# A change to a kernel

A Trainium2 kernel in raw Bass. Each change is traced through the code before it is run; then its result is given, and at the end why.

## The inputs

From the reference program:

~~~python
kernel_name = 'mk_recurrent_d1_jaxref_r8_ce7b84'
~~~

The reference program's inputs, by name, type and shape:

~~~text
L0_attn_x: float32 [8, 512, 128]
L0_attn_A: float32 [64, 64]
L0_attn_dt_A: float32 []
L0_attn_B_w: float32 [64, 128]
L0_attn_B_b: float32 [64]
L0_attn_C_w: float32 [64, 128]
L0_attn_C_b: float32 [64]
L0_attn_D_w: float32 [128, 64]
L0_attn_D_b: float32 [128]
L0_attn_conv_w: float32 [128, 1, 3]
L0_attn_conv_b: float32 [128]
L0_attn_gate_w: float32 [256, 128]
L0_attn_gate_b: float32 [256]
L0_attn_ln_in_g: float32 [128]
L0_attn_ln_in_b: float32 [128]
L0_attn_ln_st_g: float32 [64]
L0_attn_ln_st_b: float32 [64]
L0_ffn_ln_gamma: float32 [128]
L0_ffn_ln_beta: float32 [128]
L0_ffn_abel_w: float32 [128, 128]
L0_ffn_abel_b: float32 [128]
L0_ffn_moe_gate_w: float32 [128, 8]
L0_ffn_moe_gate_b: float32 [8]
L0_ffn_ew1: float32 [8, 128, 256]
L0_ffn_eb1: float32 [8, 256]
L0_ffn_ew2: float32 [8, 256, 128]
L0_ffn_eb2: float32 [8, 128]
L0_ffn_gens: float32 [3, 128, 128]
L0_ffn_gc_w: float32 [256, 1]
L0_ffn_gc_b: float32 [1]
~~~

## The kernel

This version passes the check below. Parts that the changes do not touch are left out, as marked.

~~~python
from contextlib import ExitStack
import concourse.bass as bass
from concourse import mybir
ALU = mybir.AluOpType
ACT = mybir.ActivationFunctionType
AX_X = mybir.AxisListType.X
F32 = mybir.dt.float32
BF16 = mybir.dt.bfloat16
I32 = mybir.dt.int32
P = 128
EPS = 1e-5
SCALE_STEPS = 5
TAYLOR = 10
UNROLL = 8
ROWS = 128
HALVES = 2
SEG = 16
ROUNDS = 5
RECORDS = 5
OUT_PLACES = 5
FIRST_STEP = 12
MAGIC_ROUNDS = 2
TOLERANCE = 1e-5
ROOT_TOLERANCE = 4e-4
NEWTON_ROUNDS = 2
ds = bass.ds
ROOT_SCALE = 0.375 ** 0.5
ROOT_MAGIC = float(0x5F3759DF - 3051435)
ROOT_LINEAR = -1.25 / ROOT_SCALE
ROOT_CONST = 1.875
MAGIC_LINEAR = -1.2512444 / ROOT_SCALE
MAGIC_CONST = 1.87624543
def build(nc, I, out):
    NB, T, H = I["L0_attn_x"].shape
    S = I["L0_attn_A"].shape[0]
    E, _, F = I["L0_ffn_ew1"].shape
    NROT = I["L0_ffn_gens"].shape[0]
    K = F // P
    SUB = T // P
    NS = NB * SUB
    L = T // SEG
    W = P + 1
    RECORD = F + K * W + K + (W + 1) // 2
    Q = NS // HALVES
    HALF_TILES = Q * P * 2 // ROWS + E - 1
    HALF_ROWS = HALF_TILES * ROWS
    TILES = HALVES * HALF_TILES
    RW = P + 1
    JUNK = HALF_ROWS + 1
    CHUNK = 3
# ... lines 51 to 53 left out
    with ExitStack() as ctx:
        sems = {}
        def sem(name):
            if name not in sems:
                sems[name] = ctx.enter_context(nc.semaphore(name))
            return sems[name]
        def sb(name, shape, dt=F32):
            return ctx.enter_context(nc.sbuf_tensor(name, shape, dt))
        banks = [ctx.enter_context(nc.psum_tensor(f"bank{i}", [P, 512], F32)) for i in range(8)]
# ... lines 63 to 67 left out
        earlier = sb("earlier", [P, P])
# ... lines 69 to 125 left out
        def fields(record):
            return (record[:, 0:F], [record[:, F + k * W:F + (k + 1) * W] for k in range(K)], record[:, F + K * W:F + K * W + K], record[:, F + K * W + K:].bitcast(BF16)[:, 0:W])
# ... lines 128 to 132 left out
        eb2_parts = nc.dram_tensor("eb2_parts", (E, 3, (W + 1) // 2), F32).ap()
# ... lines 134 to 140 left out
        X = sb("X", [P, NS, P])
# ... lines 142 to 149 left out
        CT = xaT[:, :, 0:2 * P].rearrange("p b (m n) -> p b m n", n=P)
# ... lines 151 to 162 left out
        XE, XT, EX, ET = (desk[:, i * 512:(i + 1) * 512].rearrange("p (m n) -> p m n", m=4) for i in range(4))
# ... lines 164 to 167 left out
        def buf(i):
            return fx[:, i * 512:(i + 1) * 512].rearrange("p (s h) -> p s h", s=SUB)
# ... lines 170 to 176 left out
        sorted_rows = [nc.dram_tensor(f"sorted_rows{h}", (HALF_ROWS, RW), F32).ap() for h in range(HALVES)]
        token_rows = [nc.dram_tensor(f"token_rows{h}", (JUNK + 2 * Q * P, W), F32).ap() for h in range(HALVES)]
        N_W = 21
# ... lines 180 to 205 left out
        def per_expert(ap):
            return ap.unsqueeze(2).broadcast_to([P, NS, E])
        def conv_tile(n):
            return xaT[:, n, :].rearrange("p (k n) -> p k n", k=SUB)
        def front_sync(sp):
            def load(dst, src, name="weights_loaded"):
                sp.dma_start(dst, src).then_inc(sem(name), 16)
            def as_col(name):
                return I[name].rearrange("(p a) -> p a", a=1)
# ... lines 215 to 259 left out
            def table(ins):
                tables[0] += 1
                ins.then_inc(sem("table"), 1)
                pool.wait_ge(sem("table"), tables[0])
            def ones_where(out, base, compare):
                table(pool.memset(out, 0.0))
                return pool.affine_select(out=out, in_=out, compare_op=compare, fill=1.0, base=base, pattern=[[-1, P]], channel_multiplier=1)
# ... lines 267 to 299 left out
            def bias_step(ins):
                bias_steps.append(ins)
                ins.then_inc(sem("bias_parts"), 1)
                pool.wait_ge(sem("bias_parts"), len(bias_steps))
            def own(i, shape):
                return ident[0:3, i:i + 1].unsqueeze(2).broadcast_to([3] + shape)
# ... lines 306 to 334 left out
        def front_tensor(pe):
            def z_transposes(n):
                pe.wait_ge(sem("z_ready"), n + 1)
                if n >= 2:
                    pe.wait_ge(sem("zT_used"), n - 1)
                for s in range(SUB):
                    t = pe.transpose(banks[7 * (n % 2)][:, s * P:(s + 1) * P], z_rows[:, n * SUB + s, :], ident[:, :])
                t.then_inc(sem("zT"), 1)
            def ew2_transposes(q):
                if q == 0:
                    pe.wait_ge(sem("ew2_loaded"), 16)
                for i in range(4):
                    t = pe.transpose(banks[3 + q][:, i * P:(i + 1) * P], ew2[:, 2 * q + i // K, i % K, :], ident[:, :])
                t.then_inc(sem("ew2_T"), 1)
            def gate_in(i):
                pe.wait_ge(sem("conv"), i + 1)
                if i < 2:
                    pe.wait_ge(sem("ew2T_copied"), i + 1)
                else:
                    pe.wait_ge(sem("gate_read"), i - 1)
                pe.matmul(banks[3 + i % 2][:, :], gate_wT[:, 1, :], xaT[:, conv_order[i], :], start=True, stop=True).then_inc(sem("gate_in"), 1)
            def tokens_product(bank, src, w, i, name):
                g = group_order[i]
                for k in range(8):
                    x = src[:, 2 * g + k // 4, (k % 4) * P:(k % 4 + 1) * P]
                    t = pe.matmul(banks[bank][:, k * S:(k + 1) * S], x, w, start=True, stop=True)
                t.then_inc(sem(name), 1)
            def B_product(i):
                pe.wait_ge(sem("gated"), min(2 * i + 3, NB))
                if i >= 2:
                    pe.wait_ge(sem("B_copied"), i - 1)
                elif i == 0:
                    pe.wait_ge(sem("ew2T_copied"), 3)
                    pe.wait_ge(sem("B_centred"), 1)
                tokens_product(5 * (1 - i % 2), gi, B_wT[:, :], i, "B_proj")
            def ew2_rotation(e):
                if e >= 2:
                    pe.wait_ge(sem("ew2r_ready"), e - 1)
                for k in range(K):
                    t = pe.matmul(banks[1 + e % 2][:, k * W:(k + 1) * W], ew2T[:, e, k, :], Rall[:, :], start=True, stop=True)
                t.then_inc(sem("ew2_rotated"), 1)
            def router(n):
                if n == 0:
                    pe.wait_ge(sem("small_loaded"), 32)
                    pe.wait_ge(sem("ew2T_copied"), 4)
                pe.wait_ge(sem("zT_used"), n + 1)
                for q in range(n * SUB, (n + 1) * SUB):
                    x = xT[:, n, (q % SUB) * P:(q % SUB + 1) * P]
                    t = pe.matmul(banks[6][:, q * E:(q + 1) * E], x, router_w[:, :], start=True, stop=True)
                t.then_inc(sem("router"), 1)
# ... lines 385 to 419 left out
            for k in range(SCALE_STEPS):
# ... lines 421 to 432 left out
                elif k == 3:
                    z_transposes(7)
                else:
                    gate_in(0)
                if k == 1:
# ... lines 438 to 485 left out
        def front_scalar(act):
# ... lines 487 to 490 left out
            def ew2_copy(q):
                act.wait_ge(sem("ew2_T"), q + 1)
                act.copy(ew2T[:, 2 * q:2 * q + 2, :, :], banks[3 + q][:, :].rearrange("p (e k f) -> p e k f", e=2, k=K)).then_inc(sem("ew2T_copied"), 1)
            def affine(n):
                act.wait_ge(sem("zT"), n + 1)
                z = banks[7 * (n % 2)][:, :]
                act.activation(xpad[:, n * SUB + 1:(n + 1) * SUB + 1, :], z.rearrange("p (k n) -> p k n", k=SUB), ACT.Identity,
                               bias=col["ln_in_b"], scale=col["ln_in_g"]).then_inc(sem("affine"), 1)
                act.activation(xT[:, n, :], z, ACT.Identity, bias=col["ln_beta"], scale=col["ln_gamma"]).then_inc(sem("zT_used"), 1)
            def conv_centre(i):
                n = conv_order[i]
                act.wait_ge(sem("affine"), n + 1)
                act.activation(conv_tile(n), xpad[:, n * SUB + 1:(n + 1) * SUB + 1, :], ACT.Identity, bias=col["conv_b"], scale=conv_w1)\
                   .then_inc(sem("conv_centre"), 1)
            def gate(i):
                act.wait_ge(sem("gate_in"), i + 1)
                act.activation(gi[:, conv_order[i], :], banks[3 + i % 2][:, :], ACT.Tanh, scale=0.5, bias=half_gate_b).then_inc(sem("gate_read"), 1)
            def rotated_copy(e):
                act.wait_ge(sem("ew2_rotated"), e + 1)
                act.copy(experts[:, e, F:F + K * W], banks[1 + e % 2][:, 0:K * W]).then_inc(sem("ew2r_ready"), 1)
# ... lines 511 to 534 left out
            for k in range(SCALE_STEPS + 1):
                if k == 0:
                    act.wait_ge(sem("exp_T"), 1)
                else:
                    act.wait_ge(sem("square_T"), k)
                act.copy(ET[:, :, :], banks[2][:, :].rearrange("p (m n) -> p m n", m=4)).then_inc(sem("squared_T"), 1)
# ... lines 541 to 577 left out
        def front_vector(dve):
            steps = {"norm_step": 0, "matrix_step": 0, "routing_step": 0}
            def step(ins, name):
                steps[name] += 1
                ins.then_inc(sem(name), 1)
                dve.wait_ge(sem(name), steps[name])
            def stats(n):
                if n % 2 == 0:
                    dve.wait_ge(sem("x_loaded"), 64)
                for s in range(SUB):
                    t = dve.bn_stats(st[:, n * SUB + s, :], X[:, n * SUB + s, :])
                t.then_inc(sem("stats"), 1)
            def z_tile(n):
                for s in range(SUB):
                    q = n * SUB + s
                    t = dve.tensor_scalar(z_rows[:, q, :], X[:, q, :], rz[:, q:q + 1], nmz[:, q:q + 1], ALU.mult, ALU.add)
                t.then_inc(sem("z_ready"), 1)
            def conv(*tiles):
                for i in tiles:
# ... lines 597 to 600 left out
                    elif n == 0:
                        dve.wait_ge(sem("edges"), 4)
                    else:
                        dve.wait_ge(sem("affine"), n + 2)
                    o = conv_tile(n)
# ... lines 606 to 613 left out
            def gated(i):
                n = conv_order[i]
                dve.wait_ge(sem("gate_read"), i + 1)
                dve.scalar_tensor_tensor(out=gi[:, n, :], in0=gi[:, n, :], scalar=1.0, in1=xaT[:, n, :], op0=ALU.add, op1=ALU.mult).then_inc(sem("gated"), 1)
            def B_copy(i):
                g = group_order[i]
                dve.wait_ge(sem("B_proj"), i + 1)
                dve.tensor_tensor(Dv[:, g * 8:g * 8 + 8, :], banks[5 * (1 - i % 2)][:, :].rearrange("p (k n) -> p k n", n=S),
                                  bias_all[:, 2, :].unsqueeze(1).broadcast_to([P, 8, S]), ALU.add).then_inc(sem("B_copied"), 1)
            def norm_statistics(part):
# ... lines 624 to 632 left out
                elif part == 1:
# ... lines 634 to 637 left out
                    dve.scalar_tensor_tensor(out=nm1, in0=mean, scalar=-1.0, in1=r1, op0=ALU.mult, op1=ALU.mult)
                else:
                    dve.wait_ge(sem("std_ready"), 2)
                    step(dve.reciprocal(rz, tmp), "norm_step")
# ... lines 642 to 661 left out
            for k in range(TAYLOR - 1, 0, -1):
# ... lines 663 to 667 left out
                elif k == 2:
                    z_tile(0)
                else:
                    z_tile(1)
                dve.wait_ge(sem("taylor_product"), TAYLOR - k)
# ... lines 673 to 678 left out
            for k in range(SCALE_STEPS):
# ... lines 680 to 683 left out
                elif k == 3:
                    z_tile(7)
                else:
                    conv(0)
                dve.wait_ge(sem("square_T"), k + 1)
# ... lines 689 to 717 left out
            def largest(logits, m, r, onehot, chosen):
                step(dve.tensor_reduce(m, logits, AX_X, ALU.max), "routing_step")
                step(dve.tensor_tensor(onehot, logits, per_expert(m), ALU.is_equal), "routing_step")
                step(dve.tensor_tensor(onehot, onehot, rank[:, :, :], ALU.mult), "routing_step")
                step(dve.tensor_reduce(r, onehot, AX_X, ALU.max), "routing_step")
                step(dve.tensor_tensor(chosen, rank[:, :, :], per_expert(r), ALU.is_equal), "routing_step")
# ... lines 724 to 788 left out
        def first_start(dve):
            dve.wait_ge(sem("drive_sum"), 1)
            dve.tensor_scalar(kept_old, banks[1][:, 0:S], 1.0 / (8 * P), None, ALU.mult).then_inc(sem("mean_drive"), 1)
            dve.wait_ge(sem("mean_drive"), 1)
            square(dve, q_now, kept_old).then_inc(sem("norm"), 1)
            dve.wait_ge(sem("norm"), 1)
            first_guess(dve, 1)
            cubic(dve, y_now, z_now, y_now, "root", 1, MAGIC_LINEAR, MAGIC_CONST)
            dve.wait_ge(sem("root"), 1)
            dve.tensor_scalar(start_now, kept_old, y_now, None, ALU.mult).then_inc(sem("state"), 1)
# ... lines 799 to 818 left out
        HALF = UNROLL // 2
        PER = L + 1
        PER0 = L - FIRST_STEP + 1
        BASE = PER0 + (ROUNDS - 1) * PER
        def turns(r):
            return PER0 + (r - 1) * PER if r else 0
        def roots_before(r):
            return PER0 + (r - 1) * L if r else 1
        psY, psS, psF = banks[0][:, 0:S], banks[0][:, S:3 * S], banks[0][0:1, 3 * S:3 * S + P]
        psN, psN2, psK = banks[0][:, S:2 * S], banks[0][:, 2 * S:3 * S], banks[0][:, 5 * S:6 * S]
        def state(r, k):
            return Wst[:, k, :] if r == ROUNDS - 1 else ring[:, k % UNROLL, :]
        def cubic(dve, out, z, y, name, count, linear=ROOT_LINEAR, const=ROOT_CONST):
            dve.scalar_tensor_tensor(out=w_now, in0=z, scalar=linear, in1=z, op0=ALU.add, op1=ALU.mult).then_inc(sem("root_w"), 1)
            dve.wait_ge(sem("root_w"), count)
            dve.scalar_tensor_tensor(out=out, in0=w_now, scalar=const, in1=y, op0=ALU.add, op1=ALU.mult).then_inc(sem(name), 1)
        def square(dve, q, prev):
            return dve.tensor_tensor_reduce(sqj[:, :], prev, prev, ROOT_SCALE / S, ROOT_SCALE * EPS, ALU.mult, ALU.add, q)
        def first_guess(dve, count):
            dve.tensor_scalar(y_now.bitcast(I32), q_now.bitcast(I32), -0.5, ROOT_MAGIC, ALU.mult, ALU.add).then_inc(sem("root_y"), 1)
            dve.wait_ge(sem("root_y"), count)
            dve.scalar_tensor_tensor(out=z_now, in0=y_now, scalar=y_now, in1=q_now, op0=ALU.mult, op1=ALU.mult).then_inc(sem("root_z"), 1)
            dve.wait_ge(sem("root_z"), count)
        def root(dve, r, k, prev):
            turn = roots_before(r) + k - (0 if r else FIRST_STEP)
            rho = Rho[:, k:k + 1]
            if r < MAGIC_ROUNDS:
# ... lines 846 to 848 left out
                cubic(dve, rho, z_now, y_now, "root", turn, MAGIC_LINEAR, MAGIC_CONST)
            else:
                z = z_all[:, k:k + 1]
                dve.tensor_tensor_reduce(sqj[:, :], prev, prev, guess_scale[:, k:k + 1], guess_eps[:, k:k + 1], ALU.mult, ALU.add, z)\
                   .then_inc(sem("norm"), 1)
                dve.wait_ge(sem("norm"), turn)
                if r < ROUNDS - NEWTON_ROUNDS:
                    cubic(dve, rho, z, rho, "root", turn)
                else:
                    dve.scalar_tensor_tensor(out=rho, in0=z, scalar=1.5, in1=rho, op0=ALU.add, op1=ALU.mult).then_inc(sem("root"), 1)
        def vector_step(dve, r, k, while_waiting):
            first = 0 if r else FIRST_STEP
            turn = turns(r) + k - first + 1
            prev = state(r, k - 1) if k > first else start_now
            dve.wait_ge(sem("state"), turn)
            dve.transpose(wT[:, :], prev).then_inc(sem("state_T"), 1)
            if k == first:
                while_waiting()
                if r == ROUNDS - 1:
                    dve.wait_ge(sem(f"scattered{HALVES - 1}"), 16 * 2 * Q)
                dve.wait_ge(sem("product"), turn)
# ... lines 870 to 877 left out
        def vector_boundary(dve, r):
# ... lines 879 to 883 left out
            dve.tensor_scalar(ends[:, :], last, Rho[:, L:L + 1], None, ALU.mult).then_inc(sem("state_T"), 1)
            if MAGIC_ROUNDS - 1 <= r < ROUNDS - 1:
                unit = ROOT_SCALE if r + 1 < ROUNDS - NEWTON_ROUNDS else -0.5
                dve.scalar_tensor_tensor(out=guess_scale[:, 1:], in0=Rho[:, 1:], scalar=unit / S, in1=Rho[:, 1:], op0=ALU.mult, op1=ALU.mult)
                dve.scalar_tensor_tensor(out=guess_eps[:, 1:], in0=Rho[:, 1:], scalar=unit * EPS, in1=Rho[:, 1:], op0=ALU.mult, op1=ALU.mult)\
                   .then_inc(sem("guess"), 1)
            dve.wait_ge(sem("product"), turn)
            if r < 2:
                dve.tensor_copy(kept_old if r == 0 else secant_y, psN2)
                if r == 1:
                    dve.tensor_copy(new_old, psN)
                dve.tensor_copy(start_now, psN).then_inc(sem("state"), 1)
            elif r < ROUNDS - 1:
                dve.wait_ge(sem("secant"), 7 * (r - 2) + 5)
                dve.tensor_tensor_reduce(sqk[:, :], secant_x, psN2, x_inverse, x_offset, ALU.mult, ALU.add, x_factor).then_inc(sem("secant"), 1)
# ... lines 899 to 903 left out
                dve.scalar_tensor_tensor(out=start_now, in0=secant_y, scalar=x_factor, in1=psN, op0=ALU.mult, op1=ALU.add).then_inc(sem("state"), 1)
            else:
                dve.tensor_tensor(gaps[:, 0:S], psN, start_now, ALU.subtract).then_inc(sem("gap"), 1)
            if MAGIC_ROUNDS - 1 <= r < ROUNDS - 1:
                dve.wait_ge(sem("guess"), r - MAGIC_ROUNDS + 2)
        def secant_part(dve, r, k):
# ... lines 910 to 932 left out
        def vector_check(dve):
            dve.tensor_scalar(gaps[:, S:S + L], z_all[:, 1:L + 1], -2.0 * TOLERANCE / ROOT_TOLERANCE, -TOLERANCE / ROOT_TOLERANCE, ALU.mult, ALU.add)\
               .then_inc(sem("gap"), 1)
            dve.memset(ends[:, :], 0.0).then_inc(sem("cleared"), 1)
            dve.wait_ge(sem("gap"), 2)
            dve.tensor_scalar(below[:, :], gaps[:, :], TOLERANCE, None, ALU.is_le).then_inc(sem("check"), 1)
            dve.wait_ge(sem("check"), 1)
            dve.scalar_tensor_tensor(out=gaps[:, :], in0=gaps[:, :], scalar=-TOLERANCE, in1=below[:, :], op0=ALU.is_ge, op1=ALU.mult).then_inc(sem("check"), 1)
            dve.wait_ge(sem("check"), 2)
            dve.tensor_reduce(close[:, 0:1], gaps[:, :], AX_X, ALU.min).then_inc(sem("close_col"), 1)
        def vector_verdict(dve):
            dve.wait_ge(sem("close_row"), 1)
            dve.tensor_reduce(close1[:, 0:1], psF, AX_X, ALU.min).then_inc(sem("check"), 1)
            dve.wait_ge(sem("check"), 3)
            dve.tensor_copy(agreed[:, :], close1[:, 0:1]).then_inc(sem("agreed"), 1)
        def tensor_step(pe, turn):
            pe.wait_ge(sem("state_T"), turn)
            pe.sem_inc(sem("tick"), 1)
            for c in range(2):
                for a in range(4):
                    q = slice(32 * a, 32 * a + 32)
                    t = pe.matmul(psY[q], wT[q, 32 * c:32 * c + 32], Mrep[q, c, :], start=(c == 0), stop=(c == 1))
            t.then_inc(sem("product"), 1)
        def tensor_boundary(pe, turn):
            pe.wait_ge(sem("state_T"), turn)
            pe.matmul(psN, shift[:, :], ends[:, :], start=True, stop=True)
            pe.matmul(psN2, shift2[:, :], ends[:, :], start=True, stop=True).then_inc(sem("product"), 1)
        def vector_round(dve, r):
            def step(turn, count, prev, u, d):
                dve.wait_ge(sem("state"), turn)
                dve.transpose(wT[:, :], prev).then_inc(sem("state_T"), 1)
                exact_root(count, prev, rs[:, u:u + 1])
                dve.wait_ge(sem("product"), turn)
                dve.scalar_tensor_tensor(out=ring[:, u, :], in0=psY, scalar=rs[:, u:u + 1], in1=d, op0=ALU.mult, op1=ALU.add)\
                   .then_inc(sem("state"), 1)
# ... lines 968 to 1014 left out
        def tensor_round(pe, r):
            with pe.Fori(0, L // UNROLL) as j:
                for u in range(UNROLL):
                    tensor_step(pe, BASE + r * PER + j * UNROLL + u + 1)
            tensor_boundary(pe, BASE + r * PER + PER)
        def pool_round(pool, r):
            with pool.Fori(0, L // UNROLL) as j:
                for h in range(2):
                    at = j * UNROLL + h * HALF
                    part = slice(h * HALF, (h + 1) * HALF)
                    pool.wait_ge(sem("state"), BASE + r * PER + j * UNROLL + (h + 1) * HALF + 1)
                    pool.tensor_copy(Wst[:, ds(at, HALF), :], ring[:, part, :]).then_inc(sem("stored"), 1)
                    pool.tensor_copy(Rho[:, ds(at, HALF)], rs[:, part]).then_inc(sem("stored"), 1)
        def fallback(eng, one_round, redo):
            eng.wait_ge(sem("agreed"), 1)
            settled = eng.value_load(agreed[0:1, 0:1], min_val=0, max_val=1)
            with eng.If(settled < 1):
                if one_round is not None:
                    with eng.Fori(0, SEG) as r:
                        one_round(eng, r)
                redo(eng)
            eng.end_ifs()
        bank_in, bank_pre, bank_side = banks[5], banks[6], banks[7]
        gates = gi.rearrange("p b (s h) -> p b s h", s=SUB)
        abel = xT.rearrange("p b (s h) -> p b s h", s=SUB)
        outb = abel
        neg_half = sb("neg_half", [P, P])
        diagonals = experts[:, :, :].rearrange("p e r -> p (e r)")[:, 0:NB // HALVES * SUB * 2 * P]\
            .rearrange("p (n s j h) -> p n s j h", n=NB // HALVES, s=SUB, j=2)
        STEPS = (L - FIRST_STEP) + (ROUNDS - 1) * L
        def round_of(t):
            r, k = divmod(t + FIRST_STEP, L)
            return r, k, t + 1 + r
        LAST = STEPS - L
        SLOTS = TILES + 3
        FIRST_SLOT = 20
        SLOT_AT = {}
# ... lines 1052 to 1055 left out
        LAST_SLOT = max(SLOT_AT)
        ABEL_AT = {0: 0, 4: 1, 8: 2, 12: 3, 16: 4, 25: 5, 43: 6, 61: 7}
        GATE_AT = {1: 0, 5: 1, 9: 2, 13: 3, 17: 4, 31: 5, 49: 6, 67: 7}
        ROWS_AT = {3: 0, 7: 1, 11: 2, 15: 3, 19: 4, 37: 5, 55: 6, 73: 7}
        C_AT = {79: 0, 85: 1, 91: 2, 97: 3, 103: 4, 109: 5, 115: 6, 121: 7}
        SCATTER_LEAD = 12
        SCATTERS_AT = {t: (2, 1, 2, 1, 2)[t % 5] for t in range(20)}
# ... lines 1063 to 1065 left out
        MIX_AT = [79, 86, 93, 100, 122, 127, 132, 137]
        VALUES_PER_STEP = 2
        SUMMED = NB // HALVES
        def hidden_bank(g):
            return banks[1 + g % 2][:, 0:F]
        def out_bank(g):
            return banks[3 + g % 2][:, 0:W]
        def record_of(g):
            return fields(record[:, g % RECORDS])
        def value_steps(n):
            return MIX_AT[n] + 5, MIX_AT[n] + 5 + (3 * SUB + VALUES_PER_STEP - 1) // VALUES_PER_STEP
        def factors_before(n):
            return 5 * min(n, SUMMED) + 4 * max(n - SUMMED, 0)
        def summed_bank(n):
            return banks[1 + n - SUMMED]
        def factors(n):
            at = gains[:, n % 2]
            return (at[:, 0:2, :].rearrange("p a s -> p (a s)").rearrange("p (s j) -> p s j", j=2), at[:, 2, :], at[:, 3, :],
                    at[:, 4:6, :].rearrange("p a s -> p (a s)").rearrange("p (s j) -> p s j", j=2), at[:, 6, :])
        def factor_part(dve, n, part):
# ... lines 1086 to 1093 left out
            elif part == 2:
                dve.wait_ge(sem("factor"), factors_before(n) + 2)
                dve.wait_ge(sem("abel_rows"), n + 1)
                dve.tensor_tensor(u, u, dot_h[:, mine], ALU.add).then_inc(sem("factor"), 1)
            elif n >= SUMMED:
                dve.wait_ge(sem("mix_tanh"), n + 1)
                dve.tensor_scalar(rest_g, th, 1.0, None, ALU.add).then_inc(sem("factor"), 1)
            else:
                dve.wait_ge(sem("mix_tanh"), n + 1)
                dve.scalar_tensor_tensor(out=a, in0=th.unsqueeze(2).broadcast_to([P, SUB, 2]), scalar=1.0, in1=weights[:, mine, :],
                                         op0=ALU.add, op1=ALU.mult).then_inc(sem("factor"), 1)
                dve.tensor_scalar(rest_g, th, -0.5, 0.5, ALU.mult, ALU.add).then_inc(sem("factor"), 1)
        def value_part(dve, n, i):
# ... lines 1107 to 1114 left out
            if part < 2:
                t = dve.scalar_tensor_tensor(out=v[:, s, :], in0=pulls[:, n % 4, s, part, 0:P], scalar=a[:, s, part:part + 1], in1=v[:, s, :],
                                             op0=ALU.mult, op1=ALU.add)
                if s == SUB - 1:
                    t.then_inc(sem("value_part"), 1)
            else:
                t = dve.scalar_tensor_tensor(out=v[:, s, :], in0=abel[:, n, s, :], scalar=rest_g[:, s:s + 1], in1=v[:, s, :],
                                             op0=ALU.mult, op1=ALU.add)
                if s == SUB - 1:
                    t.then_inc(sem("ffn"), 1)
        def base_part(dve, n):
            dve.wait_ge(sem("mix_rows"), n + 1)
            dve.tensor_tensor(values[n % 4], values[n % 4], abel[:, n], ALU.add).then_inc(sem("base"), 1)
        def summed_part(dve, n, s):
            _, _, _, _, twice_g = factors(n)
            v = values[n % 4]
            if s == 0:
                dve.wait_ge(sem("factor"), factors_before(n) + 4)
                dve.wait_ge(sem("base"), n - SUMMED + 1)
                dve.wait_ge(sem("summed"), n - SUMMED + 1)
            t = dve.scalar_tensor_tensor(out=v[:, s, :], in0=summed_bank(n)[:, s * P:(s + 1) * P], scalar=twice_g[:, s:s + 1], in1=v[:, s, :],
                                         op0=ALU.mult, op1=ALU.add)
            if s == SUB - 1:
                t.then_inc(sem("ffn"), 1)
        def silu_part(dve, n):
            dve.wait_ge(sem("silu"), n + 1)
            v = values[n % 4]
            dve.scalar_tensor_tensor(out=v, in0=silus[n % 2], scalar=1.0, in1=v, op0=ALU.add, op1=ALU.mult).then_inc(sem("activated"), 1)
        def gate_part(dve, n):
            if n >= SUMMED:
                dve.wait_ge(sem("silu"), n + 1)
                dve.scalar_tensor_tensor(out=gates[:, n], in0=gates[:, n], scalar=1.0, in1=silus[n % 2], op0=ALU.add, op1=ALU.mult).then_inc(sem("mixed"), 1)
                return
            dve.wait_ge(sem("activated"), n + 1)
            dve.scalar_tensor_tensor(out=gates[:, n], in0=gates[:, n], scalar=1.0, in1=values[n % 4], op0=ALU.add, op1=ALU.mult).then_inc(sem("mixed"), 1)
# ... lines 1150 to 1172 left out
        def scalar_mix(act, n, t):
# ... lines 1174 to 1176 left out
            def x_rows(first, end):
                for s in range(first, end):
                    q = n * SUB + s
                    i = act.activation(v[:, s, :], X[:, q, :], ACT.Identity, scale=r1[:, q:q + 1], bias=nm1[:, q:q + 1])
                if end == SUB:
                    i.then_inc(sem("mix_rows"), 1)
# ... lines 1183 to 1193 left out
                act.wait_ge(sem("mixed"), n - SUMMED + 1)
# ... lines 1195 to 1200 left out
            elif n >= SUMMED and at == 8:
                act.wait_ge(sem("ffn"), n + 1)
                if n - 2 >= SUMMED:
                    act.wait_ge(sem("mixed"), n - 1)
                else:
                    act.wait_ge(sem("activated"), n - 1)
                act.activation(silus[n % 2], v, ACT.Silu).then_inc(sem("silu"), 1)
            elif n < SUMMED and t == value_steps(n)[1]:
                act.wait_ge(sem("ffn"), n + 1)
                if n >= 2:
                    act.wait_ge(sem("activated"), n - 1)
                act.activation(silus[n % 2], v, ACT.Tanh, scale=0.5).then_inc(sem("silu"), 1)
        def state_rows(n):
            return Wst[:, n * SUB:(n + 1) * SUB, :]
        def normalise(eng, again, n):
            r = Rho[:, n * SUB + 1:(n + 1) * SUB + 1]
            eng.tensor_tensor(state_rows(n), state_rows(n), r.unsqueeze(2).broadcast_to([P, SUB, S]), ALU.mult).then_inc(sem("normalised"), 1)
        def normalise_rows(act, n):
            act.wait_ge(sem("root"), roots_before(ROUNDS - 1) + (n + 1) * SUB)
            for q in range(n * SUB, (n + 1) * SUB):
                t = act.activation(Wst[:, q, :], Wst[:, q, :], ACT.Identity, scale=Rho[:, q + 1:q + 2])
            t.then_inc(sem("normalised"), 1)
        def state_transposes(pe, again, n):
            pe.wait_ge(sem("normalised"), NB * again + n + 1)
            if again or n:
                pe.wait_ge(sem("state_affine"), NB * again + n)
            else:
                pe.wait_ge(sem("rows_T"), TILES)
            for i in range(2):
                q = 2 * n + i
                t = pe.transpose(bank_in[:, i * P:(i + 1) * P], Wst[:, 2 * q:2 * q + 2, :].rearrange("p k n -> p (k n)"), ident[:, :])
            t.then_inc(sem("cs_T"), 1)
        def state_affine(act, again, n):
            act.wait_ge(sem("cs_T"), NB * again + n + 1)
            act.activation(csT[:, 2 * n:2 * n + 2, :], bank_in[:, 0:2 * P].rearrange("p (k n) -> p k n", k=2), ACT.Identity,
                           scale=col["ln_st_g"], bias=col["ln_st_b"]).then_inc(sem("state_affine"), 1)
        def scaled_by_C(dve, again, n):
            dve.wait_ge(sem("state_affine"), NB * again + n + 1)
            cs = csT[:, 2 * n:2 * n + 2, :]
            dve.tensor_tensor(cs, cs, CT[:, n], ALU.mult).then_inc(sem("csT"), 1)
        def ssm_bank(n):
            return (bank_side, bank_pre)[n % 2]
        def ssm_product(pe, again, n):
            pe.wait_ge(sem("csT"), NB * again + n + 1)
            if again or n >= 2:
                pe.wait_ge(sem("gated_ssm"), NB * again + n - 1)
            else:
                pe.wait_ge(sem("CT_copied"), NB)
            o = ssm_bank(n)
            pe.matmul(o[:, :], ones3[:, :], D_b3, start=True, stop=False)
            for s in range(SUB):
                t = pe.matmul(o[:, s * P:(s + 1) * P], csT[:, 2 * n + s // 2, :], D_wT[:, s % 2, :], start=False, stop=(s == SUB - 1))
            t.then_inc(sem("ssm"), 1)
        def gated_ssm(dve, again, n):
            dve.wait_ge(sem("ssm"), NB * again + n + 1)
            if not again:
                dve.wait_ge(sem("mixed"), n + 1)
            dve.scalar_tensor_tensor(out=outb[:, n], in0=ssm_bank(n)[:, :].rearrange("p (s h) -> p s h", s=SUB), scalar=0.25 if n < SUMMED else 0.5,
                                     in1=gates[:, n], op0=ALU.mult, op1=ALU.mult).then_inc(sem("gated_ssm"), 1)
        def residual(pool, again, n):
            pool.wait_ge(sem("gated_ssm"), NB * again + n + 1)
            pool.tensor_tensor(outb[:, n], outb[:, n], X[:, n * SUB:(n + 1) * SUB, :], ALU.add).then_inc(sem("final_rows"), 1)
        def store(sp, again, n):
            sp.wait_ge(sem("final_rows"), NB * again + n + 1)
            sp.dma_start(out.rearrange("b (q k) h -> (b q) k h", k=L)[:, n * SUB:(n + 1) * SUB, :], outb[:, n]).then_inc(sem("out_stored"), 16)
        def vector_redo(dve):
            dve.wait_ge(sem("out_stored"), 16 * NB)
            for n in range(NB):
                normalise(dve, 1, n)
            for n in range(NB):
                scaled_by_C(dve, 1, n)
                gated_ssm(dve, 1, n)
        def tensor_redo(pe):
            for n in range(NB):
                state_transposes(pe, 1, n)
                if n:
                    ssm_product(pe, 1, n - 1)
            ssm_product(pe, 1, NB - 1)
        def scalar_redo(act):
            for n in range(NB):
                state_affine(act, 1, n)
        def pool_redo(pool):
            for n in range(NB):
                residual(pool, 1, n)
        def store_redo(sp):
            for n in range(NB):
                store(sp, 1, n)
            sp.wait_ge(sem("out_stored"), 16 * NB * 2)
        def summed_at(t):
            for n in range(SUMMED, NB):
                if 0 <= t - MIX_AT[n] < SUB:
                    return n, t - MIX_AT[n]
            return None
        def tail_at(t, first):
            n, off = divmod(t - LAST - first, SUB)
            return n if off == 0 and 0 <= n < NB else None
        with nc.Block() as block:
            @block.tensor
            def _(pe):
                def abel_pre(n):
                    if n:
                        pe.wait_ge(sem("abel_rows"), n)
                    pe.matmul(bank_pre[:, :], abel_in[:, :], xT[:, n, :], start=True, stop=True).then_inc(sem("abel_pre"), 1)
                def gate_pre(n):
                    if n:
                        pe.wait_ge(sem("abel_rows"), n)
                    pe.matmul(bank_side[:, :], ones3[:, :], gate_b3, start=True, stop=False)
                    for s in range(SUB):
                        t = pe.matmul(bank_side[:, s * P:(s + 1) * P], xaT[:, n, s * P:(s + 1) * P], gate_wT[:, 0, :], start=False, stop=(s == SUB - 1))
                    t.then_inc(sem("gate_pre"), 1)
                def abel_transposes(n):
                    pe.wait_ge(sem("abel"), n + 1)
                    pe.wait_ge(sem("gate"), n + 1)
                    for s in range(SUB):
                        o = bank_pre[:, s * W:(s + 1) * W] if s < SUB - 1 else bank_side[:, 0:W]
                        t = pe.matmul(o, abel_now[:, s, :], ident_gc[:, :], start=True, stop=True)
                    t.then_inc(sem("abel_T"), 1)
                def C_proj(n):
                    pe.wait_ge(sem("abel_rows"), NB)
                    if n:
                        pe.wait_ge(sem("CT_copied"), n)
                    pe.matmul(bank_side[:, :], C_wT[:, :, :].rearrange("p a n -> p (a n)"), xaT[:, n, :], start=True, stop=True).then_inc(sem("C_proj"), 1)
                def rows_transpose(g):
                    if g % CHUNK == 0:
                        c = g // CHUNK
                        pe.wait_ge(sem(f"rows_in{c % 3}"), 16 * (c // 3 + 1))
                    if g:
                        pe.wait_ge(sem("rows_T"), g)
                    pe.transpose(bank_in[:, 0:P], rows_in[:, g % (3 * CHUNK), 0:P], ident[:, :]).then_inc(sem("rows_seen"), 1)
                def layer1(g):
                    w, _, _, _ = record_of(g)
                    pe.wait_ge(sem(f"record{g % RECORDS}"), 16 * (g // RECORDS + 1))
                    pe.wait_ge(sem("rows_T"), g + 1)
                    for k in range(K):
                        t = pe.matmul(hidden_bank(g)[:, k * P:(k + 1) * P], w[:, k * P:(k + 1) * P], rows_T[:, g % 2, :], start=True, stop=True)
                    t.then_inc(sem("pre_hidden"), 1)
                def layer2(g):
                    _, w, _, bias = record_of(g)
                    pe.wait_ge(sem("hidden"), g + 1)
                    if g >= 2:
                        pe.wait_ge(sem("rows_copied_out"), g - 1)
                    o = out_bank(g)
                    for k in range(K):
                        pe.matmul(o, hidden[:, g % 2, k, :], w[k], start=(k == 0), stop=False)
                    pe.matmul(o, ones_all3[:, :], bias, start=False, stop=True).then_inc(sem("rows_done"), 1)
                def summed_rows(n, s):
                    if s == 0:
                        pe.wait_ge(sem(f"pulled{n % 4}"), 16 * (n // 4 + 1))
                    if (n, s) == (SUMMED, 0):
                        pe.wait_ge(sem("neg_half"), 1)
                        pe.wait_ge(sem("hidden"), TILES)
                        pe.wait_ge(sem("rows_copied_out"), TILES)
                    pe.wait_ge(sem("diagonal"), (n - SUMMED) * SUB + s + 1)
                    o = summed_bank(n)[:, s * P:(s + 1) * P]
                    pe.matmul(o, neg_half[:, :], abel[:, n, s, :], start=True, stop=False)
                    for j in range(2):
                        t = pe.matmul(o, diagonals[:, n - SUMMED, s, j, :], pulls[:, n % 4, s, j, 0:P], start=False, stop=(j == 1))
                    if s == SUB - 1:
                        t.then_inc(sem("summed"), 1)
                def keep_warm(times, bank):
                    for _ in range(times):
                        pe.matmul(banks[bank][:, :], ones_all3[:, :], bias_all3[:, 1].rearrange("p s h -> p (s h)"), start=True, stop=True)
                front_tensor(pe)
                pe.wait_ge(sem("eb2_copied"), 1)
                pe.wait_ge(sem("ew2r_ready"), E)
                pe.wait_ge(sem("bias3_ready"), 1)
                pe.wait_ge(sem("sort_tables"), 1)
                pe.wait_ge(sem("weights_loaded"), 16 * N_W)
                keep_warm(12, 2)
                for t in range(STEPS):
                    r, k, turn = round_of(t)
                    if r == ROUNDS - 2 and k == 0:
                        pe.wait_ge(sem("state_T"), turn)
                        pe.matmul(psK, shift[:, :], start_now, start=True, stop=True)
                    tensor_step(pe, turn)
                    if t < FIRST_SLOT and t not in ABEL_AT and t not in GATE_AT and t not in ROWS_AT:
                        keep_warm(2, 2)
                    elif t > LAST_SLOT and t not in C_AT and tail_at(t, 6) is None and tail_at(t, 9) is None and summed_at(t) is None:
                        if t >= MIX_AT[NB - 1]:
                            pe.wait_ge(sem("ffn"), SUMMED + 1)
                        keep_warm(4, 4 if MIX_AT[SUMMED] <= t < MIX_AT[NB - 1] else 1)
                    if t in SLOT_AT:
                        j = SLOT_AT[t]
                        if 2 <= j < TILES + 2:
                            layer1(j - 2)
                        if j < TILES:
                            rows_transpose(j)
                        if j >= 3:
                            layer2(j - 3)
                    if t in ABEL_AT:
                        abel_pre(ABEL_AT[t])
                    if t in GATE_AT:
                        gate_pre(GATE_AT[t])
                    if t in ROWS_AT:
                        abel_transposes(ROWS_AT[t])
                    if t in C_AT:
                        C_proj(C_AT[t])
                    if summed_at(t) is not None:
                        summed_rows(*summed_at(t))
                    n = tail_at(t, 6)
                    if n is not None:
                        state_transposes(pe, 0, n)
                    n = tail_at(t, 9)
                    if n is not None:
                        ssm_product(pe, 0, n)
                    if k == L - 1:
                        tensor_boundary(pe, turn + 1)
                state_transposes(pe, 0, NB - 1)
                ssm_product(pe, 0, NB - 2)
                pe.wait_ge(sem("close_col"), 1)
                pe.transpose(psF, close[:, 0:1], ident[:, :]).then_inc(sem("close_row"), 1)
                ssm_product(pe, 0, NB - 1)
                fallback(pe, tensor_round, tensor_redo)
            @block.scalar
            def _(act):
                def C_rows(n):
                    act.wait_ge(sem("C_proj"), n + 1)
                    for a in range(2):
                        half = slice(a * S, (a + 1) * S)
                        t = act.activation(CT[half, n, :, :], bank_side[half, :].rearrange("p (m a h) -> p m a h", m=2, a=2)[:, :, a, :],
                                           ACT.Identity, bias=C_b_col[half])
                    t.then_inc(sem("CT_copied"), 1)
                def abel_gelu(n):
                    act.wait_ge(sem("abel_pre"), n + 1)
                    if n:
                        act.wait_ge(sem("abel_T"), n)
                    act.activation(abel_now, bank_pre[:, :].rearrange("p (s h) -> p s h", s=SUB), ACT.Gelu, bias=abel_b_col).then_inc(sem("abel"), 1)
                def gate_tanh(n):
                    act.wait_ge(sem("gate_pre"), n + 1)
                    act.activation(gi[:, n, :], bank_side[:, :], ACT.Tanh, scale=0.5).then_inc(sem("gate"), 1)
                def abel_copies(n):
                    act.wait_ge(sem("abel_T"), n + 1)
                    three = bank_pre[:, 0:3 * W].rearrange("p (s w) -> p s w", w=W)
                    q = n * SUB
                    act.copy(abel[:, n, 0:3, :], three[:, :, 0:P])
                    act.copy(abel[:, n, 3, :], bank_side[:, 0:P])
                    act.activation(dot_h[:, q:q + 3], three[:, :, P], ACT.Identity, scale=0.5, bias=half_gc_b)
                    act.activation(dot_h[:, q + 3:q + 4], bank_side[:, P:W], ACT.Identity, scale=0.5, bias=half_gc_b).then_inc(sem("abel_rows"), 1)
                def rows_transposed(g):
                    act.wait_ge(sem("rows_seen"), g + 1)
                    if g >= 2:
                        act.wait_ge(sem("pre_hidden"), g - 1)
                    act.activation(rows_T[:, g % 2, :], bank_in[:, 0:P], ACT.Identity, scale=col["ln_gamma"], bias=col["ln_beta"]).then_inc(sem("rows_T"), 1)
                def gelus(g):
                    _, _, bias, _ = record_of(g)
                    act.wait_ge(sem("pre_hidden"), g + 1)
                    if g >= 2:
                        act.wait_ge(sem("rows_done"), g - 1)
                    for k in range(K):
                        t = act.activation(hidden[:, g % 2, k, :], hidden_bank(g)[:, k * P:(k + 1) * P], ACT.Gelu, bias=bias[:, k:k + 1])
                    t.then_inc(sem("hidden"), 1)
                def rows_copied(g):
                    act.wait_ge(sem("rows_done"), g + 1)
                    if g >= OUT_PLACES:
                        act.wait_ge(sem(f"rows_out{g % OUT_PLACES}"), 16 * (g // OUT_PLACES))
                    act.copy(rows_out[:, g % OUT_PLACES, :], out_bank(g)).then_inc(sem("rows_copied_out"), 1)
                front_scalar(act)
                act.wait_ge(sem("weights_ready"), 1)
                act.activation(neg_half[:, :], ident[:, :], ACT.Identity, scale=-0.5).then_inc(sem("neg_half"), 1)
                for t in range(STEPS + 12):
                    if t in SLOT_AT:
                        j = SLOT_AT[t]
                        if 2 <= j < TILES + 2:
                            gelus(j - 2)
                        if j < TILES:
                            rows_transposed(j)
                        if j >= 3:
                            rows_copied(j - 3)
                    if t in ABEL_AT:
                        abel_gelu(ABEL_AT[t])
                    if t in GATE_AT:
                        gate_tanh(GATE_AT[t])
                    if t in ROWS_AT:
                        abel_copies(ROWS_AT[t])
                    if t in C_AT:
                        C_rows(C_AT[t])
                    for n in range(NB):
                        scalar_mix(act, n, t)
                    n = tail_at(t, 5)
                    if n is not None and n < NB - 1:
                        normalise_rows(act, n)
                    n = tail_at(t, 6)
                    if n is not None:
                        state_affine(act, 0, n)
                fallback(act, None, scalar_redo)
            @block.vector
            def _(dve):
                def while_waiting(t):
                    for n in range(NB):
                        vector_mix(dve, n, t)
                    n = tail_at(t, 8)
                    if n is not None:
                        scaled_by_C(dve, 0, n)
                    n = tail_at(t, 11)
                    if n is not None:
                        gated_ssm(dve, 0, n)
                    n = tail_at(t, 12)
                    if n is not None:
                        residual(dve, 0, n)
                front_vector(dve)
                first_start(dve)
                for t in range(STEPS):
                    r, k, turn = round_of(t)
                    vector_step(dve, r, k, lambda: while_waiting(t))
                    secant_part(dve, r, k)
                    if k == L - 1:
                        vector_boundary(dve, r)
                normalise(dve, 0, NB - 1)
                scaled_by_C(dve, 0, NB - 2)
                vector_check(dve)
                scaled_by_C(dve, 0, NB - 1)
                for t in range(STEPS, STEPS + 12):
                    for n in range(NB):
                        vector_mix(dve, n, t)
                vector_verdict(dve)
                residual(dve, 0, NB - 3)
                gated_ssm(dve, 0, NB - 2)
                residual(dve, 0, NB - 2)
                gated_ssm(dve, 0, NB - 1)
                residual(dve, 0, NB - 1)
                fallback(dve, vector_round, vector_redo)
            @block.gpsimd
            def _(pool):
                def scatter(i):
                    h, i = divmod(i, 2 * Q)
                    q, j = h * Q + i // 2, i % 2
                    pool.indirect_dma_start(sorted_rows[h], bass.IndirectOffsetOnAxis(ap=slots[:, j, q:q + 1], axis=0), sort_rows[:, q, :], None)\
                        .then_inc(sem(f"scattered{h}"), 16)
                def row_numbers(c):
                    mine = slice(c * CHUNK, (c + 1) * CHUNK)
                    here = slice((c % 3) * CHUNK, (c % 3 + 1) * CHUNK)
                    pool.wait_ge(sem(f"rows_in{c % 3}"), 16 * (c // 3 + 1))
                    pool.tensor_tensor(token_rows_i[:, mine], row_numbers_in[:, here].squeeze(2), row_shift_i[:, mine], ALU.add)\
                        .then_inc(sem("token_rows"), 1)
                def rows_back(g):
                    h = g // HALF_TILES
                    pool.wait_ge(sem("token_rows"), g // CHUNK + 1)
                    pool.wait_ge(sem("rows_copied_out"), g + 1)
                    pool.indirect_dma_start(token_rows[h], bass.IndirectOffsetOnAxis(ap=token_rows_i[:, g:g + 1], axis=0), rows_out[:, g % OUT_PLACES, :], None)\
                        .then_inc(sem(f"rows_out{g % OUT_PLACES}"), 16)
                front_gpsimd(pool)
                pool.sem_inc(sem("stored"), 2)
                pool.wait_ge(sem("rows_cleared"), 16 * HALVES)
                pool.wait_ge(sem("slots_ready"), 1)
                for i in range(SCATTER_LEAD):
                    scatter(i)
                sent = SCATTER_LEAD
                for t in range(STEPS):
                    r, k, turn = round_of(t)
                    j = SLOT_AT.get(t - 1)
                    paced = sem("state_T") if r < MAGIC_ROUNDS else sem("product")
                    if j is not None and 3 <= j:
                        pool.wait_ge(paced, turn)
                        rows_back(j - 3)
                    for _ in range(SCATTERS_AT.get(t, 0)):
                        pool.wait_ge(paced, turn)
                        scatter(sent)
                        sent += 1
                    j = SLOT_AT.get(t)
                    if j is not None and j < TILES and j % CHUNK == 0:
                        if j == 0:
                            pool.wait_ge(sem("tiles_known"), 2)
                        row_numbers(j // CHUNK)
                fallback(pool, pool_round, pool_redo)
            @block.sync
            def _(sp):
                def fetch(g):
                    e = sp.value_load(expert_of[0:1, g:g + 1], min_val=0, max_val=E - 1)
                    if g >= RECORDS:
                        sp.wait_ge(sem("rows_done"), g - RECORDS + 1)
                    sp.dma_start(record[:, g % RECORDS], experts[:, ds(e, 1), :].squeeze(1)).then_inc(sem(f"record{g % RECORDS}"), 16)
                def load_rows(c):
                    h, t = divmod(c * CHUNK, HALF_TILES)
                    if t == 0:
                        sp.wait_ge(sem(f"scattered{h}"), 16 * 2 * Q)
                    if c >= 3:
                        sp.wait_ge(sem("rows_seen"), (c - 2) * CHUNK)
                        sp.wait_ge(sem("token_rows"), c - 2)
                    at = (c % 3) * CHUNK
                    sp.dma_start(rows_in[:, at:at + CHUNK, :], sorted_rows[h][t * ROWS:(t + CHUNK) * ROWS, :].rearrange("(c p) h -> p c h", p=P))\
                      .then_inc(sem(f"rows_in{c % 3}"), 16)
                def pull(n):
                    h, i = divmod(n, NB // HALVES)
                    if i == 0:
                        for p in range(OUT_PLACES):
                            done = len(range(p, (h + 1) * HALF_TILES, OUT_PLACES))
                            sp.wait_ge(sem(f"rows_out{p}"), 16 * done)
                    if n >= 4:
                        sp.wait_ge(sem("ffn"), n - 3)
                    first = JUNK + i * 2 * T
                    sp.dma_start(pulls[:, n % 4], token_rows[h][first:first + 2 * T, :].rearrange("(p s j) w -> p s j w", p=P, j=2)).then_inc(sem(f"pulled{n % 4}"), 16)
                front_sync(sp)
                sp.wait_ge(sem("ew1_loaded"), 16)
                sp.wait_ge(sem("ew2r_ready"), E)
                sp.wait_ge(sem("eb2_stored"), 32)
                sp.wait_ge(sem("slots_ready"), 1)
                sp.wait_ge(sem("tiles_known"), 2)
                for g in range(RECORDS):
                    fetch(g)
                for c in range(3):
                    load_rows(c)
                for g in range(TILES):
                    if g + RECORDS < TILES:
                        fetch(g + RECORDS)
                    if g % CHUNK == 0 and g // CHUNK + 3 < TILES // CHUNK:
                        load_rows(g // CHUNK + 3)
                    if g == HALF_TILES + 5:
                        for n in range(NB // HALVES):
# ... lines 1609 to 1615 left out
_INS = ["L0_attn_x", "L0_attn_A", "L0_attn_dt_A", "L0_attn_B_w", "L0_attn_B_b", "L0_attn_C_w", "L0_attn_C_b", "L0_attn_D_w",
# ... lines 1617 to 1620 left out
def kernel(**inputs):
# ... lines 1622 to 1626 left out
    arrays, I = {}, {}
    for name in _INS:
# ... lines 1629 to 1632 left out
        I[name] = nc.dram_tensor(f"in_{name}", a.shape, _mybir.dt.from_np(a.dtype), kind="ExternalInput").ap()
    out = nc.dram_tensor("out_0", inputs["L0_attn_x"].shape, _mybir.dt.float32, kind="ExternalOutput").ap()
# ... lines 1635 to 1638 left out
~~~

## The check

Each version is built for the chip and then run in the instruction-level simulator with its race detector on. The run must end, and the outputs must be finite and agree with the reference within bounds. A version can fail by a data race, a semaphore race, a deadlock, NaN or inf, wrong values, a read of memory that it has not written, or a refusal by the build. The simulator fills memory that was never written with NaN and refuses most reads of bytes that still belong to an earlier tile. The race detector takes semaphore waits and drains, with what follows from them, as order. Queue order serves between TensorE's matmuls and transposes, except in the row-tile case below; on another engine it does not order a compute instruction's write after an earlier compute instruction's read, whatever the distance. It also counts as data races, when nothing orders them, two engines on one PSUM bank and 32-partition quadrant, reads included; two matmuls from different row tiles of one tiling mode into one bank and quadrant; and two Pool instructions in which different Q7 cores both read or both write the same 16 partitions, the cores being counted from each operand's start partition. A wait on an engine's compute instruction covers its earlier compute instructions. Most reads of SBUF or PSUM bytes last written under another tensor's name are refused, padding included.

## Change 1, to the kernel above

~~~diff
--- before.py
+++ after.py
@@ -1404,7 +1404,14 @@
                     if n is not None:
                         ssm_product(pe, 0, n)
                     if k == L - 1:
+                        if r:
+                            pe.wait_ge(sem("abel_rows"), sum(at <= t for at in ROWS_AT))
+                            if r < 3:
+                                pe.wait_ge(sem("abel"), sum(at <= t for at in ABEL_AT))
+                        keep_warm(3, 6 if r else 2)
                         tensor_boundary(pe, turn + 1)
+                        if r < ROUNDS - 1:
+                            keep_warm(5, 6 if r else 2)
                 state_transposes(pe, 0, NB - 1)
                 ssm_product(pe, 0, NB - 2)
                 pe.wait_ge(sem("close_col"), 1)
~~~

### Trace

1. The diff has one hunk, in the TensorE loop at `k == L - 1`. For `r` nonzero it adds a wait on `abel_rows`, and for `r` 1 and 2 one on `abel`. It adds `keep_warm(3, 6 if r else 2)` before `tensor_boundary` and `keep_warm(5, ...)` after it when `r < ROUNDS - 1`. Each call writes a full bank (512 fp32, 128 partitions): bank 2 in round 0, otherwise bank 6, which is `bank_pre`. No semaphore is incremented.

2. Sizes: `SUB = 4` (`abel_copies` splits 3 + 1), so T = 512, L = 512/16 = 32, NB = 8 (the `ABEL_AT` values 0..7). STEPS = 20 + 4·32 = 148 and LAST = 116. The hunk runs at t = 19, 51, 83, 115 and 147, with r = 0..4.

3. Operands: `keep_warm` multiplies `ones_all3` by `bias_all3[:, 1]` with start and stop set. The unchanged `keep_warm(12, 2)` already runs after `bias3_ready`, so both operands are written before the new calls. The output is fp32, one bank wide, which is legal.

4. t = 19, bank 2. Does anything read bank 2 here? `FIRST_SLOT` is 20, so `hidden_bank` for g = 1 comes later, at slot 3 or after, in TensorE order behind these matmuls. The ScalarE read of bank 2 in the front is followed by `keep_warm(12, 2)` before the loop, and filler to the same bank continues until t = 18. The new writes add no new reader pairing; `first_start` reads bank 1.

5. t = 51, bank 6. `ROWS_AT` keys up to 51 are 3, 7, 11, 15, 19, 37, so the wait is `abel_rows` >= 6. `ABEL_AT` keys up to 51 are 0, 4, 8, 12, 16, 25, 43, so `abel` >= 7. Tile 6 was written by `abel_pre(6)` at 43 and read by `abel_gelu(6)`, whose increment brings `abel` to 7. The copies of tile 5 are covered by `abel_rows` 6. `abel_transposes(6)` at 55 reads SBUF `abel_now` and rewrites the bank with start set, so no live PSUM value is lost. `gate_pre(6)` at 49 is in bank 7.

6. Could those waits hang? ScalarE's `abel_gelu(6)` at its t = 43 needs `abel_pre` 7 and `abel_T` 6, both issued by TensorE before t = 51. At t = 83 the counts are 8 and 8; `C_proj(0)` at t = 79 has already waited for `abel_rows` NB. No cycle shows in the printed lines.

7. t = 83 and t = 115. After `abel_rows` = 8, `bank_pre` is idle until the odd `ssm_product` tiles. `C_proj` uses `bank_side`, and `summed_bank` covers banks 1 to 4. The first tail product is at t = 116 + 9 = 125, so both places are clean.

8. t = 147, r = 4. The call before `tensor_boundary` has no `r < ROUNDS - 1` guard and writes bank 6. Who uses bank 6 now? `ssm_bank(n)` gives `bank_pre` for odd n. `tail_at(t, 9)` issues `ssm_product(5)` at t = 116 + 9 + 20 = 145. Its reader, `gated_ssm(dve, 0, 5)`, comes from `tail_at(t, 11)`: t = 116 + 11 + 20 = 147.

9. Does some wait put that read before the new matmuls? The read increments `gated_ssm` to 6. TensorE's last wait on that semaphore before this place is inside `ssm_product(5)`: `n - 1` = 4. `state_transposes(6)` at 146 waits on `normalised` and `state_affine` only. The added waits are `abel_rows` >= 8, long satisfied, and none on `abel` because r = 4.

10. Does the recurrence order it? `tensor_step` at t = 147 waits for `state_T`, posted by `dve.transpose(wT[:, :], prev)`. In `vector_step` that transpose stands ahead of the callback; the call site for k > first is left out, but every line after the transpose is later than that increment. VectorE's read of bank 6 is therefore not covered by the `state_T` value consumed. The next `state_T` wait is inside `tensor_boundary`, after the three new matmuls.

11. The read covers all 128 partitions and 512 columns of bank 6, the same as the writes. The Trainium skill's PSUM page says a TensorE write and a VectorE read on one bank and quadrant are a collision unless semaphores separate them. If the writes land first, tile 5 would also take bias values instead of SSM results.

12. Rounds 0 to 3 hold up. In the last round bank 6 has a live `ssm_product(5)` result whose reader nothing orders against the new writes. The missing order exists on every schedule, so the race detector is expected to report a data race, ahead of any comparison of values.

Verdict before the run: it fails with a data race (chance of passing: 4 in 100).

### Result

The version failed with a data race.

~~~text
PsumBankConflict: PSUM bank conflict (core 0): DVE READ(bank6) and the earlier PE WRITE(bank6) both use PSUM bank 6, partitions 0-31, and nothing orders them: the earlier instruction is PE instruction #2182 and engine DVE is only synchronized with PE instructions through #2165.
Prior Instruction I-3147 :  PE Matmult out=[dt.float32@bank6_set:[[512, 128], [1, 512]]] in=[dt.bfloat16@bias3_set+512:[[1024, 128], [1, 512]], dt.bfloat16@ones3_set:[[128, 128], [1, 128]]] start_tensor_calc=True stop_tensor_calc=True tile_size=(128, 128) tile_position=(0, 0) 
Current Instruction I-6779 : DVE TensorScalarPtr wait:S[mixed]>=6 out=[dt.float32@xT_set+2560:[[4096, 128], [1, 512]]] in=[dt.float32@bank6_set:[[512, 128], [1, 512]], 0.5, dt.float32@gi_set+2560:[[4096, 128], [1, 512]]] op0=AluOpType.mult reverse0=False op1=AluOpType.mult reverse1=False apply_transpose=False is_tensor_scalar_addr=False is_scalar_tensor_tensor=True is_tensor_tensor_scan=False negate_second_output=False  update:S[gated_ssm]++1
~~~

## Trying a fix

Steps 8 to 10 found this fault. PE #2182 is the `keep_warm` write to bank 6 in round 4; DVE I-6779 is `gated_ssm` of tile 5 (`xT_set+2560`), ordered only through PE #2165. The filler needs a bank without a live product: bank 1, already filled at t = 147.

~~~diff
--- before.py
+++ after.py
@@ -1409,5 +1409,5 @@
                             if r < 3:
                                 pe.wait_ge(sem("abel"), sum(at <= t for at in ABEL_AT))
-                        keep_warm(3, 6 if r else 2)
+                        keep_warm(3, 1 if r == ROUNDS - 1 else 6 if r else 2)
                         tensor_boundary(pe, turn + 1)
                         if r < ROUNDS - 1:
~~~

At t = 147 the existing filler branch waits for `ffn` >= 5 and writes bank 1, so the last read of `summed_bank(4)` is already behind TensorE, and no printed line reads bank 1 later. The patch adds no wait and so no cycle. Rounds 1 to 3 keep bank 6 behind `abel_rows` and `abel`. The remaining risk is a second conflict at one of those earlier boundaries, or a left-out user of bank 1. Chance of passing: 92 in 100.

The patched version passed the check.

The run confirms that moving the round 4 filler to bank 1 clears the check; the patched version was not run on a chip. It cures the fault and adds no wait. The change keeps all its filler, and no overlap is given up. The `abel_rows` wait still runs at r = 4, where nothing needs it. The run tested the bank writes of rounds 0 to 3 together with this edit.

## Why change 1 failed

The check and the Trainium skill's PSUM page decide the case: a TensorE write and a VectorE read on one bank and quadrant need semaphore order. On a chip an overlap is a collision, and an earlier write with start set replaces tile 5's sums. Before the change `ssm_product(7)` was the next TensorE writer of bank 6, and its own wait for `gated_ssm` >= 6 kept it behind that read.

The trace in hindsight. The forecast before the first run was right, and steps 8 to 10 decided it. Step 10 rested partly on the left-out call site for k > first; the message supports it. In the simulator the matmul was the earlier access, which settles the condition in step 11. Steps 4 to 7 cleared rounds 0 to 3, and the patched version passed with those bank writes and their waits in place. The trace did not mention the four filler matmuls to bank 1 at t = 147, whose wait on `ffn` also protects the moved ones. No second fault showed.

To carry over. When filler matmuls are added at a point that repeats every round, work out for each round, the last one above all, whose result the target bank holds and whether a wait already passed by TensorE follows that result's reader.
